# A change to a kernel

A Trainium2 kernel in Tile for eight cores. Each change is traced through the code before it is run; then its result is given, and at the end why.

## The inputs

From the reference program:

~~~python
kernel_name = 'mk_xattn_ffn_d1_seqx_r4_bf0003'
~~~

The reference program's inputs, by name, type and shape, before any split over the cores:

~~~text
x: bfloat16 [32, 112, 256]
ctx_768: bfloat16 [32, 375, 192]
L0_xattn_Wq: bfloat16 [256, 512]
L0_xattn_Wk: bfloat16 [192, 512]
L0_xattn_Wv: bfloat16 [192, 512]
L0_xattn_Wout: bfloat16 [512, 256]
L0_xattn_bout: bfloat16 [256]
L0_ffn_Wr: bfloat16 [256, 8]
L0_ffn_rb: bfloat16 [8]
L0_ffn_W1: bfloat16 [8, 256, 512]
L0_ffn_W2: bfloat16 [8, 512, 256]
L0_ffn_W3: bfloat16 [8, 256, 512]
L0_ffn_Ws1: bfloat16 [256, 512]
L0_ffn_Ws2: bfloat16 [512, 256]
L0_ffn_Ws3: bfloat16 [256, 512]
~~~

## The kernel

This version passes the check below.

~~~python
import concourse.bass as bass
import concourse.tile as tile
from concourse import mybir
from concourse import replica_groups as rg
from concourse import dve_ops
from concourse.masks import make_identity, make_upper_triangular
BF = mybir.dt.bfloat16
F32 = mybir.dt.float32
HF = mybir.dt.float16
ACT = mybir.ActivationFunctionType
ALU = mybir.AluOpType
AX = mybir.AxisListType
NB, T, D, S, C, H, DH = 4, 112, 256, 375, 192, 8, 64
J = 125
TOK = NB * T
E, HID = 8, 512
HT = 2 * T
BIG = 3.0e38
ETS = mybir.EngineType
GENG = [ETS.PE, ETS.Activation, ETS.DVE, ETS.Pool]
SHARD = ("core_a", "core_b", "hbm")
def input_shard_spec():
    return {"x": (SHARD, None, None), "ctx_768": (SHARD, None, None)}
def kernel(tc, ins, outs):
    nc = tc.nc
    x_in, ctx_in = ins["x"], ins["ctx_768"]
    out = outs[0]
    with tc.sbuf_pool(name="const", bufs=1) as cp, tc.sbuf_pool(name="work", bufs=3) as wp:
        x = cp.tile([T, NB, D], BF, name="x")
        ctx = cp.tile([J, NB, 3, C], BF, name="ctx")
        wq = cp.tile([128, 2, 512], BF, name="wq")
        wk = cp.tile([96, 2, 512], BF, name="wk")
        wv = cp.tile([96, 2, 512], BF, name="wv")
        wo = cp.tile([128, 4, D], BF, name="wo")
        cr = ctx_in[:, :, :].rearrange("b (p r) c -> p b r c", r=3)
        nc.sync.dma_start(out=ctx[:, 0:1], in_=cr[:, 0:1])
        nc.scalar.dma_start(out=x[:], in_=x_in[:, :, :].rearrange("b t d -> t b d"))
        nc.sync.dma_start(out=wk[:], in_=ins["L0_xattn_Wk"][:, :].rearrange("(k p) n -> p k n", p=96))
        nc.scalar.dma_start(out=wq[:], in_=ins["L0_xattn_Wq"][:, :].rearrange("(k p) n -> p k n", p=128))
        nc.sync.dma_start(out=wv[:], in_=ins["L0_xattn_Wv"][:, :].rearrange("(k p) n -> p k n", p=96))
        nc.sync.dma_start(out=ctx[:, 1:4], in_=cr[:, 1:4])
        nc.sync.dma_start(out=wo[:], in_=ins["L0_xattn_Wout"][:, :].rearrange("(k p) n -> p k n", p=128))
        ident = cp.tile([128, 128], BF, name="ident")
        w1 = cp.tile([128, 9, 2, HID], BF, name="w1")
        w3 = cp.tile([128, 9, 2, HID], BF, name="w3")
        w2 = cp.tile([128, 9, 4, D], BF, name="w2")
        nc.sync.dma_start(out=w1[:, 8], in_=ins["L0_ffn_Ws1"][:, :].rearrange("(k p) n -> p k n", p=128))
        nc.sync.dma_start(out=w3[:, 8], in_=ins["L0_ffn_Ws3"][:, :].rearrange("(k p) n -> p k n", p=128))
        nc.sync.dma_start(out=w2[:, 8], in_=ins["L0_ffn_Ws2"][:, :].rearrange("(k p) n -> p k n", p=128))
        for e in range(E):
            nc.sync.dma_start(out=w1[:, e], in_=ins["L0_ffn_W1"][e, :, :].rearrange("(k p) n -> p k n", p=128))
            nc.sync.dma_start(out=w3[:, e], in_=ins["L0_ffn_W3"][e, :, :].rearrange("(k p) n -> p k n", p=128))
            nc.sync.dma_start(out=w2[:, e], in_=ins["L0_ffn_W2"][e, :, :].rearrange("(k p) n -> p k n", p=128))
        idh = cp.tile([128, 128], HF, name="idh")
        mhalf = cp.tile([T, NB], F32, name="mhalf")
        qT = cp.tile([128, 4, TOK], HF, name="qT")
        kT = cp.tile([128, 4, NB, S], HF, name="kT")
        v = cp.tile([J, NB, 3, H, DH + 1], HF, name="v")
        ctxT = cp.tile([96, NB, 2, 3, J], BF, name="ctxT")
        xb = cp.tile([T, NB, D], F32, name="xb")
        oT = cp.tile([128, NB, 4, T], HF, name="oT")
        x1 = cp.tile([T, NB, D], F32, name="x1")
        xnT = cp.tile([128, 2, TOK], HF, name="xnT")
        x2T = cp.tile([128, 2, TOK], HF, name="x2T")
        mv = cp.tile([T, 2, NB, 2], F32, name="mv")
        rz = cp.tile([T, NB, 2, 4], F32, name="rz")
        rs = cp.tile([T, 2, NB], F32, name="rs")
        def ln_stats(src, i, b):
            st = wp.tile([T, 6], F32, name="bnst")
            nc.vector.bn_stats(out=st[:], in_=src)
            nc.vector.bn_aggr(out=mv[:, i, b, :], in_=st[:])
        def ln_rstd(i, lo, hi):
            nc.vector.tensor_scalar(out=rs[:, i, lo:hi], in0=mv[:, i, lo:hi, 1], scalar1=1e-5, scalar2=None, op0=ALU.add)
            nc.gpsimd.tensor_tensor(out=rs[:, i, lo:hi], in0=rs[:, i, lo:hi], in1=mhalf[:, 0:hi - lo], op=ALU.pow)
        def ln_apply(dst, src, i, b):
            nc.vector.tensor_scalar(out=dst, in0=src, scalar1=mv[:, i, b, 0:1], scalar2=rs[:, i, b:b + 1], op0=ALU.subtract, op1=ALU.mult)
        xn = cp.tile([T, NB, D], HF, name="xn")
        x2 = cp.tile([128, NB, D], HF, name="x2")
        yT = [cp.tile([128, 2, 704], BF, name=f"yT{i}") for i in range(2)]
        mine = cp.tile([T, NB, D], BF, name="mine")
        every = cp.tile([T, NB, 8, D], BF, name="every")
        orr = out[:, :, :].rearrange("(r b) t d -> t b r d", r=8)
        zz = cp.tile([128, 512], BF, name="zz")
        bout = cp.tile([T, D], BF, name="bout")
        rb = cp.tile([T, E], BF, name="rb")
        wr = cp.tile([128, 2, E], BF, name="wr")
        lt = cp.tile([T, T], BF, name="lt")
        ones = cp.tile([T, 128], BF, name="ones")
        iota1 = cp.tile([128, 256], BF, name="iota1")
        iota8 = cp.tile([T, E], F32, name="iota8")
        sidx = cp.tile([T, 4], F32, name="sidx")
        exs = [cp.tile([J, 3, 2, 4, 128], BF, name=f"ex{i}") for i in range(2)]
        class Half:
            pass
        ybuf = [cp.tile([128, 2, 256], BF, name=f"ye{i}") for i in range(3)]
        hs = []
        for i in range(2):
            q = Half()
            q.i, q.b0, q.t0 = i, 2 * i, i * HT
            q.rkm = cp.tile([128, 2, E], F32, name=f"rkm{i}")
            q.wf = cp.tile([128, 2, E], HF, name=f"wf{i}")
            hs.append(q)
        A, B = hs
        with tc.psum_pool(name="ps", bufs=2) as pp:
            def consts():
                nc.gpsimd.dma_start(out=bout[:], in_=ins["L0_xattn_bout"][:].unsqueeze(0).to_broadcast([T, D]))
                nc.gpsimd.dma_start(out=rb[:], in_=ins["L0_ffn_rb"][:].unsqueeze(0).to_broadcast([T, E]))
                nc.gpsimd.dma_start(out=wr[:], in_=ins["L0_ffn_Wr"][:, :].rearrange("(k p) n -> p k n", p=128))
                make_upper_triangular(nc, lt[:], val=1.0, diag=False)
                nc.gpsimd.memset(ones[:], 1.0)
                nc.gpsimd.iota(iota1[:], pattern=[[1, 256]], base=1, channel_multiplier=0, allow_small_or_imprecise_dtypes=True)
                nc.gpsimd.iota(iota8[:], pattern=[[1, E]], base=0, channel_multiplier=0, allow_small_or_imprecise_dtypes=True)
                nc.gpsimd.iota(sidx[:], pattern=[[T, 4]], base=0, channel_multiplier=1, allow_small_or_imprecise_dtypes=True)
                for t in exs:
                    nc.gpsimd.memset(t[:, :, :, :, T:128], 0.0)
                nc.gpsimd.memset(v[:, :, :, :, DH:DH + 1], 1.0)
                nc.gpsimd.memset(x2[96:128], 0.0)
                for t in ybuf:
                    nc.gpsimd.memset(t[:], 0.0)
                for q in hs:
                    nc.gpsimd.memset(q.rkm[:], 0.0)
                    nc.gpsimd.memset(q.wf[:], 0.0)
            def load_ctx(b, eng="v"):
                pt = pp.tile([96, 2, 3, 128], BF, name="mm")
                for r in range(3):
                    for k in range(2):
                        nc.tensor.transpose(pt[:, k, r, 0:J], ctx[:, b, r, k * 96:(k + 1) * 96], ident[:J, :J])
                (nc.scalar.copy if eng == "a" else nc.vector.tensor_copy)(out=ctxT[:, b], in_=pt[:, :, :, 0:J])
            def kproj(b, m, eng):
                pk = pp.tile([128, S], F32, name="mm")
                for k in range(2):
                    nc.tensor.matmul(pk[:], wk[:, k, m * 128:(m + 1) * 128], ctxT[:, b, k].rearrange("p r j -> p (r j)"), start=k == 0, stop=k == 1)
                if eng == "a":
                    nc.scalar.copy(out=kT[:, m, b, :], in_=pk[:])
                else:
                    nc.vector.tensor_copy(out=kT[:, m, b, :], in_=pk[:])
            def vproj(b, r, eng):
                pv = pp.tile([J, 512], F32, name="mm")
                for k in range(2):
                    nc.tensor.matmul(pv[:], ctxT[:, b, k, r, :], wv[:, k, :], start=k == 0, stop=k == 1)
                src = pv[:].rearrange("p (h d) -> p h d", h=H)
                if eng == "a":
                    nc.scalar.copy(out=v[:, b, r, :, 0:DH], in_=src)
                else:
                    nc.vector.tensor_copy(out=v[:, b, r, :, 0:DH], in_=src)
            def qtrans(h):
                pt = pp.tile([128, 2, HT], HF, name="mm")
                for b in range(2):
                    for k in range(2):
                        nc.tensor.transpose(pt[:, k, b * T:(b + 1) * T], xn[:, 2 * h + b, k * 128:(k + 1) * 128], idh[:T, :T])
                nc.vector.tensor_copy(out=xnT[:, :, h * HT:(h + 1) * HT], in_=pt[:])
            def qproj(h, m, eng):
                hs_ = slice(h * HT, (h + 1) * HT)
                pq = pp.tile([128, HT], F32, name="mm")
                for k in range(2):
                    nc.tensor.matmul(pq[:], wq[:, k, m * 128:(m + 1) * 128], xnT[:, k, hs_], start=k == 0, stop=k == 1)
                (nc.scalar.copy if eng == "a" else nc.vector.tensor_copy)(out=qT[:, m, hs_], in_=pq[:])
            def scores(b, r):
                ex = exs[b % 2]
                if 1:
                    s = pp.tile([J, 2, 512], F32, name="s")
                    for m in range(4):
                        for g in range(2):
                            nc.tensor.matmul(s[:, g, m * T:(m + 1) * T], kT[g * 64:(g + 1) * 64, m, b, r * J:(r + 1) * J],
                                             qT[g * 64:(g + 1) * 64, m, b * T:(b + 1) * T], start=True, stop=True)
                    nc.scalar.activation(out=ex[:, r, :, :, 0:T], in_=s[:, :, 0:4 * T].rearrange("p g (m t) -> p g m t", m=4), func=ACT.Exp, scale=0.125)
            def av(b):
                ex = exs[b % 2]
                po = pp.tile([128, 2, 4, 128], F32, name="po", bufs=1)
                for m in range(4):
                    for g in range(2):
                        for r in range(3):
                            nc.tensor.matmul(po[:, g, m, 0:DH + 1], ex[:, r, g, m, :], v[:, b, r, 2 * m + g, :], start=r == 0, stop=r == 2)
                pos_[b] = po
            def norm(b):
                po = pos_[b]
                nc.vector.reciprocal(out=rz[:, b], in_=po[0:T, :, :, DH])
                o = wp.tile([T, 4, 2, DH], HF, name="o", bufs=2)
                nc.vector.tensor_tensor(out=o[:].rearrange("p m g d -> p g m d"), in0=po[0:T, :, :, 0:DH],
                                        in1=rz[:, b].unsqueeze(3).to_broadcast([T, 2, 4, DH]), op=ALU.mult)
                os_[b] = o
            def otrans(b):
                pt = pp.tile([128, 4, T], HF, name="mm")
                for m in range(4):
                    nc.tensor.transpose(pt[:, m, :], os_[b][:, m].rearrange("p g d -> p (g d)"), idh[:T, :T])
                nc.vector.tensor_copy(out=oT[:, b], in_=pt[:])
            os_, pos_ = {}, {}
            def oproj(b):
                px = pp.tile([T, D], F32, name="mm")
                for m in range(4):
                    nc.tensor.matmul(px[:], oT[:, b, m, :], wo[:, m, :], start=m == 0, stop=m == 3)
                nc.vector.tensor_tensor(out=x1[:, b, :], in0=px[:], in1=xb[:, b, :], op=ALU.add)
            def stats2(b):
                ln_stats(x1[:, b, :], 1, b)
                ln_rstd(1, b, b + 1)
            def ln2(b):
                ln_apply(x2[0:T, b, :], x1[:, b, :], 1, b)
            def x2t(b, eng="v"):
                pt = pp.tile([128, 2, T], HF, name="mm")
                for k in range(2):
                    nc.tensor.transpose(pt[:, k, :], x2[0:T, b, k * 128:(k + 1) * 128], idh[:T, :T])
                (nc.scalar.copy if eng == "a" else nc.vector.tensor_copy)(out=x2T[:, :, b * T:(b + 1) * T], in_=pt[:])
            def ptile(shape, dt=F32):
                return pp.tile(shape, dt, name="mm")
            def safe1(q):
                z = rz[:, q.b0:q.b0 + 2].rearrange("p b g m -> p (b g m)")
                lo = wp.tile([T, 16], BF, name="lo", bufs=1)
                q.cok = wp.tile([T, 16], BF, name="cok", bufs=1)
                nc.vector.tensor_scalar(out=lo[:], in0=z, scalar1=1e-30, scalar2=None, op0=ALU.is_ge)
                nc.vector.scalar_tensor_tensor(out=q.cok[:], in0=z, scalar=1e20, in1=lo[:], op0=ALU.is_le, op1=ALU.mult)
            def safe2(q):
                pc = ptile([1, 16])
                nc.tensor.matmul(pc[:], ones[:, 0:1], q.cok[:], start=True, stop=True)
                q.cnt = wp.tile([1, 1], mybir.dt.int32, name="cnt")
                with nc.allow_low_precision(reason="a count up to 1792"):
                    nc.vector.tensor_reduce(out=q.cnt[:], in_=pc[:], axis=AX.X, op=ALU.add)
            def guard(q):
                _, vals = nc.values_load_multi_w_load_instructions(q.cnt[:], engines=GENG, min_val=0, max_val=16 * T,
                                                                   skip_runtime_bounds_check_because="a sum of 16 x 112 zeros and ones")
                with tc.If(vals[0] < 16 * T, preferred_fallthrough_block=False):
                    for b in (q.b0, q.b0 + 1):
                        exact(b)
                    if q.i:
                        w = wp.tile([1, 1], F32, name="f")
                        nc.scalar.activation(out=w[:], in_=x1[0:1, 0, 0:1], func=ACT.Silu)
            def exact(b):
                p, pn = (mine[:, 2 * i:2 * i + 2, :].rearrange("p b d -> p (b d)")[:, 0:S] for i in range(2))
                pT = yT[1][0:J, 0, 0:3 * T].rearrange("p (r t) -> p r t", r=3)
                of = yT[1][:, 1, 0:4 * T].rearrange("p (m t) -> p m t", m=4)
                for m in range(4):
                    for g in range(2):
                        gs = slice(g * 64, (g + 1) * 64)
                        ps = ptile([T, S])
                        nc.tensor.matmul(ps[:], qT[gs, m, b * T:(b + 1) * T], kT[gs, m, b, :], start=True, stop=True)
                        f = wp.tile([T, 4], F32, name="f")
                        nc.vector.tensor_reduce(out=f[:, 0:1], in_=ps[:], axis=AX.X, op=ALU.max)
                        nc.vector.tensor_scalar(out=f[:, 1:2], in0=f[:, 0:1], scalar1=-0.125, scalar2=None, op0=ALU.mult)
                        nc.scalar.activation(out=p, in_=ps[:], func=ACT.Exp, bias=f[:, 1:2], scale=0.125, accum_out=f[:, 2:3])
                        nc.vector.reciprocal(out=f[:, 3:4], in_=f[:, 2:3])
                        nc.vector.tensor_scalar(out=pn, in0=p, scalar1=f[:, 3:4], scalar2=None, op0=ALU.mult)
                        pt = ptile([J, 3, T], BF)
                        for r in range(3):
                            nc.tensor.transpose(pt[:, r], pn[:, r * J:(r + 1) * J], ident[:T, :T])
                        nc.scalar.copy(out=pT, in_=pt[:])
                        po = ptile([64, T])
                        for r in range(3):
                            nc.tensor.matmul(po[:], v[:, b, r, 2 * m + g, 0:DH], pT[:, r], start=r == 0, stop=r == 2)
                        nc.scalar.copy(out=of[gs, m], in_=po[:])
                px = ptile([T, D])
                for m in range(4):
                    nc.tensor.matmul(px[:], of[:, m], wo[:, m, :], start=m == 0, stop=m == 3)
                nc.vector.tensor_tensor(out=x1[:, b, :], in0=px[:], in1=xb[:, b, :], op=ALU.add)
                stats2(b)
                ln2(b)
                x2t(b)
            def route1(q):
                q.pl = ptile([T, 2, E])
                for b in range(2):
                    for k in range(2):
                        nc.tensor.matmul(q.pl[:, b, :], x2T[:, k, q.t0 + b * T:q.t0 + (b + 1) * T], wr[:, k, :], start=k == 0, stop=k == 1)
                sel = wp.tile([T, 2, E], F32, name="sel")
                lg = wp.tile([T, 2, E], F32, name="lg", bufs=1)
                yield
                nc.vector.scalar_tensor_tensor(out=sel[:], in0=q.pl[:], scalar=0.0625, in1=rb[:].unsqueeze(1).to_broadcast([T, 2, E]), op0=ALU.mult, op1=ALU.add)
                nc.scalar.copy(out=lg[:], in_=q.pl[:])
                mx = wp.tile([T, 2, 8], F32, name="mx")
                ix = wp.tile([T, 2, 8], mybir.dt.uint32, name="ix")
                yield
                for b in range(2):
                    nc.vector.max(out=mx[:, b], in_=sel[:, b])
                yield
                for b in range(2):
                    nc.vector.max_index(out=ix[:, b], in_max=mx[:, b], in_values=sel[:, b])
                yield
                idx = wp.tile([T, 2, 2], F32, name="idx")
                nc.vector.tensor_copy(out=idx[:].rearrange("p k b -> p b k"), in_=ix[:, :, 0:2])
                yield
                G = wp.tile([T, 2, 2, 2, E], BF, name="G")
                q.G = G
                i8 = iota8[:].unsqueeze(1).to_broadcast([T, 4, E])
                ib = idx[:].rearrange("p k b -> p (k b)").unsqueeze(2).to_broadcast([T, 4, E])
                for k in range(2):
                    i8 = iota8[:].unsqueeze(1).to_broadcast([T, 2, E])
                    ib = idx[:, k].unsqueeze(2).to_broadcast([T, 2, E])
                    nc.vector.tensor_tensor(out=G[:, k, 0], in0=i8, in1=ib, op=ALU.is_equal)
                    nc.vector.tensor_tensor(out=G[:, k, 1], in0=i8, in1=ib, op=ALU.is_gt)
                yield
                q.M = wp.tile([T, 2, 2, E], BF, name="M")
                nc.vector.tensor_tensor(out=q.M[:], in0=G[:, 0], in1=G[:, 1], op=ALU.add)
                q.df = wp.tile([T, 2, E], F32, name="df")
                t2 = wp.tile([T, 2, E], F32, name="t2")
                dl = q.dl = wp.tile([T, 2], F32, name="dl")
                nc.vector.tensor_tensor(out=q.df[:], in0=G[:, 0, 0], in1=G[:, 1, 0], op=ALU.subtract)
                yield
                nc.vector.tensor_tensor(out=t2[:], in0=q.df[:], in1=lg[:], op=ALU.mult)
                yield
                nc.vector.tensor_reduce(out=dl[:], in_=t2[:], axis=AX.X, op=ALU.add)
            def shapes(q, h):
                ns = q.ns
                if 1:
                    nc.tensor.move_shape(q.sp[h:h + 4], [[(1, n)] for n in ns[h:h + 4]])
                    nc.vector.move_shape(q.sv[h:h + 4], [[(1, n)] for n in ns[h:h + 4]])
                    nc.scalar.move_shape(q.sa[h:h + 4], [[(1, n), (256, 2)] for n in ns[h:h + 4]])
                    nc.scalar.move_shape(q.sb[h:h + 4], [[(1, n), (256, 4)] for n in ns[h:h + 4]])
                    nc.vector.move_shape(q.sw[h:h + 4], [[(1, n), (256, 2)] for n in ns[h:h + 4]])
            def route2(q):
                M = q.M
                rk = ptile([128, 4, 2 * E])
                q.rk = rk
                cn = rk[:, 2, :].rearrange("p (s e) -> p s e", s=2)
                for b in range(2):
                    nc.tensor.matmul(cn, ones[:], M[:, :, b, :], start=b == 0, stop=b == 1)
                nc.tensor.matmul(rk[0:T, 0, 0:E], lt[:], M[:, 0, 0, :], start=True, stop=True)
                nc.tensor.matmul(rk[0:T, 0, E:2 * E], lt[:], M[:, 0, 1, :], start=True, stop=False)
                nc.tensor.matmul(rk[0:T, 0, E:2 * E], ones[:, 0:T], M[:, 0, 0, :], start=False, stop=True)
                ci = wp.tile([1, 2, E], mybir.dt.int32, name="ci")
                nc.vector.tensor_scalar(out=ci[:, 0], in0=rk[0:1, 2, 0:E], scalar1=1.0, scalar2=None, op0=ALU.max)
                nc.vector.tensor_copy(out=ci[:, 1], in_=rk[0:1, 2, E:2 * E])
                q.ci = ci
                nc.vector.scalar_tensor_tensor(out=q.rkm[0:T], in0=rk[0:T, 0, :].rearrange("p (b e) -> p b e", b=2), scalar=1.0, in1=M[:, 0], op0=ALU.add, op1=ALU.mult)
                q.pos = wp.tile([T, 2, E], F32, name="pos")
                offc = wp.tile([T, E], F32, name="offc")
                nc.vector.tensor_copy(out=offc[:], in_=rk[0:T, 2, E:2 * E])
                nc.vector.tensor_tensor(out=q.pos[:], in0=rk[0:T, 0, :].rearrange("p (b e) -> p b e", b=2), in1=offc[:].unsqueeze(1).to_broadcast([T, 2, E]), op=ALU.add)
            def route3(q):
                q.th = wp.tile([T, 2], F32, name="th")
                nc.scalar.activation(out=q.th[:], in_=q.dl[:], func=ACT.Tanh, scale=0.03125)
                t2 = wp.tile([T, 2, E], F32, name="t2")
                nc.vector.tensor_tensor(out=t2[:], in0=q.df[:], in1=q.th[:].unsqueeze(2).to_broadcast([T, 2, E]), op=ALU.mult)
                nc.vector.tensor_tensor(out=q.wf[0:T], in0=t2[:], in1=q.M[:, 0], op=ALU.add)
            def late_regs(q):
                _, v4 = nc.values_load_multi_w_load_instructions(q.ci[:, 1, 4:8], engines=[ETS.DVE], min_val=0, max_val=2 * HT,
                                                                 skip_runtime_bounds_check_because="a prefix sum of counts of 448 slots")
                q.offv = {5: v4[1], 7: v4[3]}
            def regs(q):
                q.offv = {}
                ci = q.ci
                _, ns = nc.values_load_multi_w_load_instructions(ci[:, 0], engines=[ETS.PE, ETS.Activation, ETS.DVE], min_val=1, max_val=HT,
                                                                 skip_runtime_bounds_check_because="a count of tokens, at least 1")
                _, q.off = nc.values_load_multi_w_load_instructions(ci[:, 1], engines=[ETS.Pool], min_val=0, max_val=2 * HT,
                                                                   skip_runtime_bounds_check_because="a prefix sum of counts of 448 slots")
                s0 = q.i * E
                q.sp = [nc.tensor.shape_register(s0 + e) for e in range(E)]
                q.sa = [nc.scalar.shape_register(s0 + e) for e in range(E)]
                q.sb = [nc.scalar.shape_register(16 + s0 + e) for e in range(E)]
                q.sv = [nc.vector.shape_register(s0 + e) for e in range(E)]
                q.sw = [nc.vector.shape_register(16 + s0 + e) for e in range(E)]
                q.ns = ns
            def places(q):
                pk = wp.tile([T, 2, 2, E], F32, name="pk")
                for k in range(2):
                    nc.vector.tensor_tensor(out=pk[:, k], in0=q.G[:, k, 0], in1=q.pos[:], op=ALU.mult)
                pkr = wp.tile([T, 4], F32, name="pkr")
                nc.vector.tensor_reduce(out=pkr[:], in_=pk[:].rearrange("p k b e -> p (k b) e"), axis=AX.X, op=ALU.add)
                pkh = wp.tile([T, 4], HF, name="pkh")
                nc.vector.tensor_copy(out=pkh[:], in_=pkr[:])
                yield
                pr = ptile([128, 4, T])
                for j in range(4):
                    nc.tensor.matmul(pr[:, j], pkh[:, j:j + 1].to_broadcast([T, 128]), idh[0:T, 0:T], start=True, stop=True)
                prs = wp.tile([T, 2, HT], HF, name="prs", bufs=1)
                nc.scalar.copy(out=prs[:].rearrange("p k t -> p (k t)"), in_=pr[0:T].rearrange("p j t -> p (j t)"))
                yield
                eq = wp.tile([T, 2, 4, HT], HF, name="eq", bufs=1)
                q.PT = wp.tile([T, 4, HT], HF, name="PT", bufs=2)
                for c in range(4):
                    for k in range(2):
                        nc.vector.tensor_scalar(out=eq[:, k, c], in0=prs[:, k], scalar1=sidx[:, c:c + 1], scalar2=None, op0=ALU.is_equal)
                    (nc.vector if q.i else nc.gpsimd).tensor_tensor(out=q.PT[:, c], in0=eq[:, 0, c], in1=eq[:, 1, c], op=ALU.add)
                    yield
            def shared_up(q, pr, defer=False):
                if pr == 0:
                    q.hTs = wp.tile([128, 4, 256], BF, name="hTs", bufs=2)
                hT = q.hTs
                if 1:
                    pt = pp.tile([128, 2, 2, 256], F32, name="s")
                    for i, w in ((0, w3), (1, w1)):
                        for j in range(2):
                            m = pr * 2 + j
                            for k in range(2):
                                nc.tensor.matmul(pt[:, i, j, 0:HT], w[:, 8, k, m * 128:(m + 1) * 128], x2T[:, k, q.t0:q.t0 + HT], start=k == 0, stop=k == 1)
                    sl = wp.tile([128, 2, 256], BF, name="sl")
                    nc.scalar.activation(out=sl[:, :, 0:HT], in_=pt[:, 0, :, 0:HT], func=ACT.Silu)
                    mul = lambda: nc.vector.tensor_tensor(out=hT[:, pr * 2:pr * 2 + 2, 0:HT], in0=pt[:, 1, :, 0:HT], in1=sl[:, :, 0:HT], op=ALU.mult)
                    return mul if defer else mul()
            def shared_down(q, b):
                hT = q.hTs
                if 1:
                    py = ptile([T, D])
                    for m in range(4):
                        nc.tensor.matmul(py[:], hT[:, m, b * T:(b + 1) * T], w2[:, 8, m, :], start=m == 0, stop=m == 3)
                    nc.vector.tensor_tensor(out=x1[:, q.b0 + b, :], in0=py[:], in1=x1[:, q.b0 + b, :], op=ALU.add)
            st = {}
            def pick(q, e):
                sv = q.sv[e]
                P = wp.tile([128, 2, 256], BF, name="P", bufs=4)
                st[q.i, e] = P
                for b in range(2):
                    nc.vector.tensor_scalar(out=P[:, b, 0:HT].shape_from_register(sv), in0=iota1[:, 0:HT].shape_from_register(sv),
                                            scalar1=q.rkm[:, b, e:e + 1], scalar2=None, op0=ALU.is_equal)
            def gather(q, e):
                sp, sa3 = q.sp[e], q.sb[e]
                P = st[q.i, e]
                g = pp.tile([128, 4, 256], F32, name="po", bufs=1)
                for c in range(2):
                    for b in range(2):
                        nc.tensor.matmul(g[:, c, 0:HT].shape_from_register(sp), x2[:, q.b0 + b, c * 128:(c + 1) * 128], P[:, b, 0:HT].shape_from_register(sp),
                                         start=b == 0, stop=b == 1)
                for i in range(2):
                    for b in range(2):
                        nc.tensor.matmul(g[:, 2 + i, 0:HT].shape_from_register(sp), q.wf[:, b, e:e + 1].to_broadcast([128, 128]), P[:, b, 0:HT].shape_from_register(sp),
                                         start=b == 0, stop=b == 1)
                xg = wp.tile([128, 4, 256], BF, name="xg", bufs=5)
                nc.scalar.activation(out=xg[:, :, 0:HT].shape_from_register(sa3), in_=g[:, :, 0:HT].shape_from_register(sa3), func=ACT.Copy)
                st[q.i, e] = [xg, None]
            def up(q, e, pr):
                sp, sa, sw = q.sp[e], q.sa[e], q.sw[e]
                xg = st[q.i, e][0]
                if pr == 0:
                    st[q.i, e][1] = wp.tile([128, 4, 256], BF, name="hT", bufs=4)
                hT = st[q.i, e][1]
                pt = pp.tile([128, 2, 2, 256], F32, name="s")
                for i, w in ((0, w3), (1, w1)):
                    for j in range(2):
                        m = pr * 2 + j
                        for k in range(2):
                            nc.tensor.matmul(pt[:, i, j, 0:HT].shape_from_register(sp), w[:, e, k, m * 128:(m + 1) * 128],
                                             xg[:, k, 0:HT].shape_from_register(sp), start=k == 0, stop=k == 1)
                sl = wp.tile([128, 2, 256], BF, name="sl")
                nc.scalar.activation(out=sl[:, :, 0:HT].shape_from_register(sa), in_=pt[:, 0, :, 0:HT].shape_from_register(sa), func=ACT.Silu)
                nc.vector.custom_op(dve_ops.TENSOR_MUL_SAT, out=hT[:, pr * 2:pr * 2 + 2, 0:HT].shape_from_register(sw), in0=pt[:, 1, :, 0:HT].shape_from_register(sw),
                                    in1=sl[:, :, 0:HT].shape_from_register(sw), s0=BIG, s1=-BIG)
            def down(q, e):
                sp, sv = q.sp[e], q.sv[e]
                xg, hT = st.pop((q.i, e))
                y = ptile([128, 2, 256])
                for c in range(2):
                    for m in range(4):
                        nc.tensor.matmul(y[:, c, 0:HT].shape_from_register(sp), w2[:, e, m, c * 128:(c + 1) * 128], hT[:, m, 0:HT].shape_from_register(sp),
                                         start=m == 0, stop=m == 3)
                ye = ybuf[(q.i * E + e) % len(ybuf)]
                nc.vector.custom_op(dve_ops.TENSOR_MUL_SAT, out=ye[:, :, 0:HT].shape_from_register(q.sw[e]), in0=y[:, :, 0:HT].shape_from_register(q.sw[e]),
                                    in1=xg[:, 2:4, 0:HT].shape_from_register(q.sw[e]), s0=BIG, s1=-BIG)
                if e in q.offv:
                    nc.vector.tensor_copy(out=yT[q.i][:, :, bass.ds(q.offv[e], HT)], in_=ye[:, :, 0:HT])
                else:
                    nc.gpsimd.tensor_copy(out=yT[q.i][:, :, bass.ds(q.off[e], HT)], in_=ye[:, :, 0:HT])
            def combine(q, cc):
                ys = wp.tile([T, 4, D], BF, name="ys", bufs=1)
                for h in range(2):
                    pt = ptile([T, 2, D], BF)
                    for c in range(2):
                        for k in range(2):
                            nc.tensor.transpose(pt[:, c, k * 128:(k + 1) * 128], yT[q.i][:, k, (2 * h + c) * T:(2 * h + c + 1) * T], ident[:])
                    if h == 0:
                        nc.scalar.copy(out=ys[:, 0:2], in_=pt[:])
                    else:
                        nc.vector.tensor_copy(out=ys[:, 2:4], in_=pt[:])
                yield
                for b in range(2):
                    py = ptile([T, D])
                    for c in range(4):
                        nc.tensor.matmul(py[:], q.PT[:, c, b * T:(b + 1) * T], ys[:, c, :], start=c == 0, stop=c == 3)
                    bb = q.b0 + b
                    nc.vector.scalar_tensor_tensor(out=mine[:, bb], in0=py[:], scalar=0.5, in1=x1[:, bb, :], op0=ALU.mult, op1=ALU.add)
                    yield
            def send(cc, bs):
                for arm in tc.SwitchCoreId([ETS.Pool, ETS.SP]):
                    rank = arm.logical % 8
                    pas = [rg.PhysicalAddress.from_phys(rg.logical_to_physical_core_id(arm.logical - rank + r, arm.node_id_4), node_id=arm.node_id_4) for r in range(8)]
                    masks = [rg.get_dma_mask_from_physical(p.phys, pas[0].phys) for p in pas]
                    for b in bs:
                        cc.remote_dma(every[:, b, rank], mine[:, b], remote_sem=cc.sems[b], pid=pas[0].pnc, routing_id=pas[0].rid, dma_engine_mask=masks[rank])
                    if rank == 0:
                        for b in bs:
                            cc.wait_inc(cc.sems[b], sum(bin(m).count("1") for m in masks), acquire=[every[:, b]])
                            nc.sync.dma_start(out=orr[:, b], in_=every[:, b])
            def warm(n, cols=512, tag="mm"):
                pd = pp.tile([128, 1024] if tag == "s" else [128, 512], F32, name=tag)
                for _ in range(n):
                    nc.tensor.matmul(pd[:, 0:cols], zz[:, 0:128], zz[:, 0:cols], start=True, stop=True)
            def attention():
                make_identity(nc, ident[:])
                nc.gpsimd.memset(mhalf[:], -0.5)
                nc.vector.memset(zz[:], 0.0)
                nc.vector.tensor_copy(out=idh[:], in_=ident[:])
                warm(5)
                load_ctx(0)
                warm(2)
                for b in range(2):
                    ln_stats(x[:, b, :], 0, b)
                ln_rstd(0, 0, 2)
                for b in range(2, NB):
                    ln_stats(x[:, b, :], 0, b)
                ln_rstd(0, 2, NB)
                for b in range(2):
                    ln_apply(xn[:, b, :], x[:, b, :], 0, b)
                consts()
                for m in range(4):
                    kproj(0, m, "a")
                    warm(1, tag="s")
                vproj(0, 0, "a")
                qtrans(0)
                vproj(0, 1, "a")
                warm(1, tag="s")
                for m in range(4):
                    qproj(0, m, "a" if m % 2 else "v")
                for b in range(2, NB):
                    ln_apply(xn[:, b, :], x[:, b, :], 0, b)
                load_ctx(1)
                nc.gpsimd.tensor_tensor(out=xb[:], in0=x[:], in1=bout[:].unsqueeze(1).to_broadcast([T, NB, D]), op=ALU.add)
                scores(0, 0)
                scores(0, 1)
                ra = route1(A)
                def ra1(k):
                    for _ in range(k):
                        next(ra, None)
                for b in range(3):
                    kproj(b + 1, 0, "v")
                    if b:
                        ln2(b - 1)
                    kproj(b + 1, 1, "a")
                    if b == 0:
                        scores(0, 2)
                        vproj(0, 2, "a")
                    kproj(b + 1, 2, "v")
                    if b:
                        av(b)
                        norm(b)
                    kproj(b + 1, 3, "a")
                    if b:
                        x2t(b - 1, "a")
                    if b == 2:
                        warm(2, tag="s")
                        guard(A)
                        ra1(1)
                        warm(2, tag="s")
                    if b < 2:
                        load_ctx(b + 2)
                    if b == 0:
                        qtrans(1)
                        av(0)
                        norm(0)
                    scores(b + 1, 0)
                    vproj(b + 1, 0, "v")
                    if b == 2:
                        ra1(4)
                    if b == 1:
                        safe1(A)
                    if b == 0:
                        qproj(1, 0, "v")
                        qproj(1, 1, "v")
                    otrans(b)
                    scores(b + 1, 1)
                    vproj(b + 1, 1, "a")
                    if b == 2:
                        ra1(2)
                    oproj(b)
                    if b == 0:
                        qproj(1, 2, "v")
                        qproj(1, 3, "v")
                    stats2(b)
                    if b == 1:
                        safe2(A)
                    if b == 2:
                        ra1(9)
                        route2(A)
                    scores(b + 1, 2)
                    vproj(b + 1, 2, "a")
            def ffn(cc):
                rb_ = route1(B)
                def rb1(k):
                    for _ in range(k):
                        next(rb_, None)
                ln2(2)
                av(3)
                norm(3)
                route3(A)
                tw = wp.tile([1, 1], F32, name="f")
                nc.scalar.activation(out=tw[:], in_=x1[0:1, 0, 0:1], func=ACT.Silu)
                regs(A)
                shapes(A, 0)
                x2t(2, "a")
                mul0 = shared_up(A, 0, True)
                pick(A, 0)
                otrans(3)
                mul0()
                gather(A, 0)
                mul1 = shared_up(A, 1, True)
                oproj(3)
                stats2(3)
                pick(A, 1)
                mul1()
                gather(A, 1)
                safe1(B)
                ln2(3)
                shapes(A, 4)
                items = [(A, 0), (A, 1), (B, -1)] + [(A, e) for e in range(2, E)] + [(B, e) for e in range(E)]
                n = len(items)
                pa, pb, ca, cb = places(A), places(B), combine(A, cc), combine(B, cc)
                def go_up(i, pr):
                    if i < n:
                        q, e = items[i]
                        shared_up(q, pr) if e < 0 else up(q, e, pr)
                def go_pick(i):
                    if i < n and items[i][1] >= 0:
                        pick(*items[i])
                def go_gather(i):
                    if i < n and items[i][1] >= 0:
                        gather(*items[i])
                def go_down(i):
                    if i >= 0:
                        q, e = items[i]
                        if e < 0:
                            shared_down(q, 0)
                            shared_down(q, 1)
                        else:
                            down(q, e)
                def nx(g, k=1):
                    return lambda: [next(g, None) for _ in range(k)]
                mid = {2: [nx(rb_, 2)], 3: [nx(rb_, 2)]}
                pre = {0: [lambda: x2t(3, "a"), lambda: safe2(B)], 2: [nx(rb_, 2)], 3: [nx(rb_, 9)],
                       4: [nx(pa)], 5: [nx(pa)], 6: [nx(pa)], 7: [nx(pa)], 8: [nx(pa), lambda: shapes(B, 4)], 9: [nx(pa), nx(pb)], 10: [nx(pb)], 11: [nx(pb)],
                       12: [nx(pb)], 13: [nx(pb)], 14: [nx(pb)]}
                post = {0: [lambda: shared_down(A, 0)], 1: [lambda: guard(B), nx(rb_)], 2: [lambda: shared_down(A, 1)], 4: [lambda: route3(B), lambda: route2(B)],
                        5: [lambda: regs(B), lambda: shapes(B, 0)],
                        12: [nx(ca)], 13: [nx(ca)], 14: [nx(ca), lambda: late_regs(B)], 15: [lambda: send(cc, (0, 1))]}
                def run(table, i):
                    for f in table.get(i, ()):
                        f()
                for i in range(n + 2):
                    go_up(i, 0)
                    go_pick(i + 3)
                    run(mid, i)
                    go_up(i, 1)
                    go_gather(i + 2)
                    run(pre, i)
                    go_down(i - 2)
                    if i >= 15:
                        warm(1)
                    run(post, i)
                warm(3)
                for _ in cb:
                    pass
            with tc.collective(replica_groups=[list(range(8))], shared_outs=[every[:]], sems=NB) as cc:
                with tc.manual_schedule(engines={ETS.PE, ETS.Activation, ETS.DVE, ETS.Pool}):
                    attention()
                    ffn(cc)
                send(cc, (2, 3))
~~~

## The check

Each version is built for the chip and then run in the instruction-level simulator with its race detector on. The run must end, and the outputs must be finite and agree with the reference within bounds. A version can fail by a data race, a semaphore race, a deadlock, NaN or inf, wrong values, a read of memory that it has not written, or a refusal by the build. The simulator fills memory that was never written with NaN and refuses most reads of bytes that still belong to an earlier tile. Tile gives a tile its slot at its first write; tiles of one tag take their slots in the order in which the code first writes them, while other ready work may be reordered; a deadlock over slots is found when the kernel is built.

## Change 1, to the kernel above

~~~diff
--- before.py
+++ after.py
@@ -99,6 +99,12 @@
             q.i, q.b0, q.t0 = i, 2 * i, i * HT
             q.rkm = cp.tile([128, 2, E], F32, name=f"rkm{i}")
             q.wf = cp.tile([128, 2, E], HF, name=f"wf{i}")
+            q.ns, q.offv = {}, {}
+            q.sp = [nc.tensor.shape_register(i * E + e) for e in range(E)]
+            q.sa = [nc.scalar.shape_register(i * E + e) for e in range(E)]
+            q.sb = [nc.scalar.shape_register(16 + i * E + e) for e in range(E)]
+            q.sv = [nc.vector.shape_register(i * E + e) for e in range(E)]
+            q.sw = [nc.vector.shape_register(16 + i * E + e) for e in range(E)]
             hs.append(q)
         A, B = hs
         with tc.psum_pool(name="ps", bufs=2) as pp:
@@ -295,14 +301,6 @@
                 nc.vector.tensor_tensor(out=t2[:], in0=q.df[:], in1=lg[:], op=ALU.mult)
                 yield
                 nc.vector.tensor_reduce(out=dl[:], in_=t2[:], axis=AX.X, op=ALU.add)
-            def shapes(q, h):
-                ns = q.ns
-                if 1:
-                    nc.tensor.move_shape(q.sp[h:h + 4], [[(1, n)] for n in ns[h:h + 4]])
-                    nc.vector.move_shape(q.sv[h:h + 4], [[(1, n)] for n in ns[h:h + 4]])
-                    nc.scalar.move_shape(q.sa[h:h + 4], [[(1, n), (256, 2)] for n in ns[h:h + 4]])
-                    nc.scalar.move_shape(q.sb[h:h + 4], [[(1, n), (256, 4)] for n in ns[h:h + 4]])
-                    nc.vector.move_shape(q.sw[h:h + 4], [[(1, n), (256, 2)] for n in ns[h:h + 4]])
             def route2(q):
                 M = q.M
                 rk = ptile([128, 4, 2 * E])
@@ -332,20 +330,25 @@
                 _, v4 = nc.values_load_multi_w_load_instructions(q.ci[:, 1, 4:8], engines=[ETS.DVE], min_val=0, max_val=2 * HT,
                                                                  skip_runtime_bounds_check_because="a prefix sum of counts of 448 slots")
                 q.offv = {5: v4[1], 7: v4[3]}
-            def regs(q):
-                q.offv = {}
-                ci = q.ci
-                _, ns = nc.values_load_multi_w_load_instructions(ci[:, 0], engines=[ETS.PE, ETS.Activation, ETS.DVE], min_val=1, max_val=HT,
-                                                                 skip_runtime_bounds_check_because="a count of tokens, at least 1")
-                _, q.off = nc.values_load_multi_w_load_instructions(ci[:, 1], engines=[ETS.Pool], min_val=0, max_val=2 * HT,
-                                                                   skip_runtime_bounds_check_because="a prefix sum of counts of 448 slots")
-                s0 = q.i * E
-                q.sp = [nc.tensor.shape_register(s0 + e) for e in range(E)]
-                q.sa = [nc.scalar.shape_register(s0 + e) for e in range(E)]
-                q.sb = [nc.scalar.shape_register(16 + s0 + e) for e in range(E)]
-                q.sv = [nc.vector.shape_register(s0 + e) for e in range(E)]
-                q.sw = [nc.vector.shape_register(16 + s0 + e) for e in range(E)]
-                q.ns = ns
+            def regs(q, engs):
+                why = "a count of tokens, at least 1, or a prefix sum of counts of 448 slots"
+                for e in engs:
+                    if e == ETS.Pool:
+                        _, q.off = nc.values_load_multi_w_load_instructions(q.ci[:, 1], engines=[e], min_val=0, max_val=2 * HT, skip_runtime_bounds_check_because=why)
+                    else:
+                        _, q.ns[e] = nc.values_load_multi_w_load_instructions(q.ci[:, 0], engines=[e], min_val=1, max_val=HT, skip_runtime_bounds_check_because=why)
+            def shapes(q, h, engs):
+                r = slice(h, h + 4)
+                for e in engs:
+                    ns = q.ns[e][r]
+                    if e == ETS.PE:
+                        nc.tensor.move_shape(q.sp[r], [[(1, n)] for n in ns])
+                    elif e == ETS.DVE:
+                        nc.vector.move_shape(q.sv[r], [[(1, n)] for n in ns])
+                        nc.vector.move_shape(q.sw[r], [[(1, n), (256, 2)] for n in ns])
+                    else:
+                        nc.scalar.move_shape(q.sa[r], [[(1, n), (256, 2)] for n in ns])
+                        nc.scalar.move_shape(q.sb[r], [[(1, n), (256, 4)] for n in ns])
             def places(q):
                 pk = wp.tile([T, 2, 2, E], F32, name="pk")
                 for k in range(2):
@@ -366,7 +369,7 @@
                 for c in range(4):
                     for k in range(2):
                         nc.vector.tensor_scalar(out=eq[:, k, c], in0=prs[:, k], scalar1=sidx[:, c:c + 1], scalar2=None, op0=ALU.is_equal)
-                    (nc.vector if q.i else nc.gpsimd).tensor_tensor(out=q.PT[:, c], in0=eq[:, 0, c], in1=eq[:, 1, c], op=ALU.add)
+                    (nc.vector if q.i and c > 1 else nc.gpsimd).tensor_tensor(out=q.PT[:, c], in0=eq[:, 0, c], in1=eq[:, 1, c], op=ALU.add)
                     yield
             def shared_up(q, pr, defer=False):
                 if pr == 0:
@@ -456,7 +459,7 @@
                         nc.scalar.copy(out=ys[:, 0:2], in_=pt[:])
                     else:
                         nc.vector.tensor_copy(out=ys[:, 2:4], in_=pt[:])
-                yield
+                    yield
                 for b in range(2):
                     py = ptile([T, D])
                     for c in range(4):
@@ -573,29 +576,32 @@
                     for _ in range(k):
                         next(rb_, None)
                 ln2(2)
+                tw = wp.tile([1, 1], F32, name="f")
+                nc.scalar.activation(out=tw[:], in_=x1[0:1, 0, 0:1], func=ACT.Silu)
+                regs(A, [ETS.DVE, ETS.Activation, ETS.Pool])
+                shapes(A, 0, [ETS.DVE, ETS.Activation])
                 av(3)
                 norm(3)
                 route3(A)
-                tw = wp.tile([1, 1], F32, name="f")
-                nc.scalar.activation(out=tw[:], in_=x1[0:1, 0, 0:1], func=ACT.Silu)
-                regs(A)
-                shapes(A, 0)
                 x2t(2, "a")
+                pick(A, 0)
                 mul0 = shared_up(A, 0, True)
-                pick(A, 0)
                 otrans(3)
+                regs(A, [ETS.PE])
+                shapes(A, 0, [ETS.PE])
                 mul0()
                 gather(A, 0)
+                pick(A, 1)
+                oproj(3)
                 mul1 = shared_up(A, 1, True)
-                oproj(3)
                 stats2(3)
-                pick(A, 1)
+                gather(A, 1)
                 mul1()
-                gather(A, 1)
                 safe1(B)
                 ln2(3)
-                shapes(A, 4)
-                items = [(A, 0), (A, 1), (B, -1)] + [(A, e) for e in range(2, E)] + [(B, e) for e in range(E)]
+                pick(A, 2)
+                shapes(A, 4, [ETS.DVE, ETS.Activation, ETS.PE])
+                items = [(A, 0), (A, 1), (A, 2), (B, -1)] + [(A, e) for e in range(3, E)] + [(B, e) for e in range(E)]
                 n = len(items)
                 pa, pb, ca, cb = places(A), places(B), combine(A, cc), combine(B, cc)
                 def go_up(i, pr):
@@ -618,13 +624,14 @@
                             down(q, e)
                 def nx(g, k=1):
                     return lambda: [next(g, None) for _ in range(k)]
-                mid = {2: [nx(rb_, 2)], 3: [nx(rb_, 2)]}
-                pre = {0: [lambda: x2t(3, "a"), lambda: safe2(B)], 2: [nx(rb_, 2)], 3: [nx(rb_, 9)],
-                       4: [nx(pa)], 5: [nx(pa)], 6: [nx(pa)], 7: [nx(pa)], 8: [nx(pa), lambda: shapes(B, 4)], 9: [nx(pa), nx(pb)], 10: [nx(pb)], 11: [nx(pb)],
+                AL = [ETS.DVE, ETS.Activation, ETS.PE]
+                mid = {2: [nx(rb_, 3)], 3: [nx(rb_, 9)]}
+                pre = {0: [lambda: x2t(3, "a"), lambda: safe2(B)], 2: [nx(rb_, 3)],
+                       5: [nx(pa)], 6: [nx(pa)], 7: [nx(pa)], 8: [nx(pa), lambda: shapes(B, 4, AL)], 9: [nx(pa), nx(pb)], 10: [nx(pa), nx(pb)], 11: [nx(pb)],
                        12: [nx(pb)], 13: [nx(pb)], 14: [nx(pb)]}
-                post = {0: [lambda: shared_down(A, 0)], 1: [lambda: guard(B), nx(rb_)], 2: [lambda: shared_down(A, 1)], 4: [lambda: route3(B), lambda: route2(B)],
-                        5: [lambda: regs(B), lambda: shapes(B, 0)],
-                        12: [nx(ca)], 13: [nx(ca)], 14: [nx(ca), lambda: late_regs(B)], 15: [lambda: send(cc, (0, 1))]}
+                post = {0: [lambda: shared_down(A, 0)], 1: [lambda: guard(B)], 3: [lambda: route3(B), lambda: route2(B)], 4: [lambda: shared_down(A, 1)],
+                        5: [lambda: regs(B, AL + [ETS.Pool]), lambda: shapes(B, 0, AL)],
+                        11: [nx(ca)], 12: [nx(ca)], 13: [nx(ca)], 14: [nx(ca), lambda: late_regs(B)], 15: [nx(ca), lambda: send(cc, (0, 1))]}
                 def run(table, i):
                     for f in table.get(i, ()):
                         f()
~~~

### Trace

1. Hunks in order.
 - `Half` setup: `q.ns, q.offv = {}, {}` and the shape-register handles `q.sp, q.sa, q.sb, q.sv, q.sw` are made at construction, with indices `i*E+e` and `16+i*E+e`.
 - The old `shapes` is removed. `regs(q, engs)` and `shapes(q, h, engs)` now act per engine, and `q.ns` is keyed by engine.
 - `places`: for B, chunks 0 and 1 of `q.PT` move to Pool.
 - `combine`: the yield moves inside the `h` loop.
 - `ffn` prologue: `tw`, register loads, picks, gathers and `shared_up(A, 1)` are reordered; `pick(A, 2)` is added; the items are reordered.
 - Tables: new trip numbers for `rb_`, `pa`, `ca`, `route2/3(B)` and `shared_down(A, 1)`.

2. Shape-register indices. Old: `s0 = q.i * E`, then `s0 + e` and `16 + s0 + e`. New: the same, 0..7 for A and 8..15 for B, with 16..23 and 24..31 for the second set on ACT and DVE. No index collides within an engine. `q.offv` is `{}` for both halves until `late_regs(B)`, which runs at post 14. `down` first tests `e in q.offv` at trip 2. Every name is bound before use.

3. Is each `q.ns[e]` present before `shapes` reads it? For A, `regs(A, [DVE, Activation, Pool])` precedes `shapes(A, 0, [DVE, Activation])`, and `regs(A, [PE])` precedes `shapes(A, 0, [PE])`. `shapes(A, 4, [DVE, Activation, PE])` follows both. For B, `regs(B, AL + [Pool])` precedes `shapes(B, 0, AL)` in post 5, and `shapes(B, 4, AL)` sits in pre 8. `q.off` comes from the Pool branch. The source `q.ci` is written by `route2(A)` at b == 2 of `attention`, and for B at post 3. Single-engine loads already occur in `late_regs`. Both move and user are on the engine that loaded the value, and 8 values per engine are loaded, as before.

4. Is each shape register set before its user? `pick(A,0)` uses `sv[0]`, set just above on DVE. `gather(A,0)` uses `sp[0]`, set by `shapes(A, 0, [PE])` directly before `mul0()`, and `sb[0]`, set earlier on ACT. `pick(A,1)`, `gather(A,1)` and `pick(A,2)` use entries 1 and 2. Between `x2t(2)` and `regs(A, [PE])` the PE runs only `shared_up` and `otrans`, with static shapes. Entry 4 of A is first used by `pick` at trip 2, after `shapes(A, 4, ...)`. All closed.

5. Item indices. New list: 0..2 = A0..A2, 3 = (B,-1), 4..8 = A3..A7, 9..16 = B0..B7; n = 17 as before.
 - Trip 0: `go_pick(3)` skips; `go_gather(2)` takes A2, whose P comes from the added `pick(A, 2)`.
 - Trip 1: pick A3; `go_gather(3)` skips.
 - Trip 2: pick A4, gather A3.
 - Trip 6: pick B0, after post 5 set B's registers; trip 7 gathers it.
 - Trip 10: pick B4, after pre 8.
 - Trip 18: down B7, after `late_regs`.
 No `st` key is read before it is set.

6. Work slots. P has `bufs=4`: at most P0, P1, P2 exist before the loop and the first two are read by gathers. xg has `bufs=5`: at trip i the gather of i+2 comes before the down of i-2, so items i-2..i+2 make five at most. hT has 4 and needs three. `hTs` has `bufs=2`: A's copy now lives to post 4 while B's is written at trip 3; two tiles, two slots.

7. PSUM slots in the prologue. Could the reorder make PE wait on something behind itself? `av(3)` takes the single "po" slot after `norm(2)`; `gather(A,0)` needs `norm(3)`, earlier on DVE; `gather(A,1)` needs the ACT copy of `gather(A,0)`, earlier on ACT. On "s", `shared_up(A,0)` and `shared_up(A,1)` follow score tiles whose Exp is earlier on ACT. Trip 0's `up` needs `mul0`, already written; its second half needs `mul1`, which stands after `gather(A,1)` but before the loop. On DVE nothing before `mul1` depends on PE work after it: `oproj(3)` and `stats2(3)` need only earlier matmuls. The order has no cycle.

8. Moved `tw`. It reads `x1[0:1, 0, 0:1]`, written by `oproj(0)`. Its Silu precedes `route3(A)`'s Tanh; the Trainium skill says the compiler back end places a table load before every activation that needs one, so order changes cost only.

9. `route1(B)`: nine steps. Mid 2 runs 1-3, pre 2 runs 4-6, mid 3's nine runs 7-9. `q.pl` is written in step 1 and read in step 2, in the same lambda, so its "mm" slot is not held across another "mm" tile. Post 3's `route3(B)` and `route2(B)` then find `q.dl`, `q.df`, `q.M`. `route1(B)` starts after `guard(B)` at post 1, so a rewritten `x2T` is seen, and `x2t(3)` ran in pre 0. `shared_up(B)` at trip 3 and `shared_down(B)` at trip 5 also follow the guard.

10. `places`: six working steps. `pa` runs at 5,6,7,8,9,10 = 6. `pb` runs at 9..14 = 6. Now `pa` and `pb` overlap at 9 and 10, while `prs` and `eq` have `bufs=1`. Does B take `prs` while A still has a reader to come? At 10 the list is `nx(pa), nx(pb)`: A's step 6 emits its last `prs` readers and then B's step 2 writes `prs`. B's `eq` first write is at 11, after A's final Pool add was issued at 10. DVE waits for that Pool add, and Pool's earlier work depends only on earlier DVE work. No cycle, only tracked waits.

11. Pool adds for B. `q.PT[:, c]` for c = 0,1 on Pool and 2,3 on DVE touch disjoint columns; operands are fp16 SBUF tiles, the kind A's half already gives Pool. No PSUM operand. The reader is `combine(B)` after trip 18, behind all six steps; Tile supplies the semaphores across Pool and PE.

12. `combine(A)`: steps are h0, h1, b0, b1, then end. `ca` runs at 11,12,13,14,15. Is `yT[0]` complete at 11? A7 is item 8, down at trip 10, before post 11. `q.PT` of A is complete at pre 10, needed at 13. `x1[:, 1]` gets its shared part at post 4, read at 14. `mine[:, 1]` is written at 14, and `send(cc, (0, 1))` is at 15. Nothing is short. `ys` with `bufs=1` frees after 14; B's use is after the loop, where `for _ in cb` drains every step. Each `pt` is copied out within its step.

13. Scratch in `exact`: `mine` and `yT[1]` are used at post 1; real writes to them come at trips 13 and 11. Closed.

14. Weighing. Every moved producer still precedes its readers, generator counts match their new yields, and one-buffer tags change hands in code order. The riskiest new access is B's write of `prs`/`eq` while A's `places` is finishing; the order `10: [nx(pa), nx(pb)]` closes it. The remaining doubt is the builder's handling of per-engine register values, whose body is not printed. The forecast is a pass.

Verdict before the run: it passes the check (chance of passing: 88 in 100).

### Result

The version passed the check.

## Why change 1 passed

A near version read memory that it had not written, or went out of bounds:

~~~text
concourse.bass_interp.WorkerFailure: Worker process crashed during simulation: 1 (exit code 1), 2 (exit code 1), 3 (exit code 1), 4 (exit code 1), 5 (exit code 1), 6 (exit code 1), 7 (exit code 1), 8 (exit code 1)
Worker 1 raised RuntimeError: Attempt to read data for sbuf tensor PT_2199 (id: 191) accessed memory that's uninitialized
(The other workers' errors are in this exception's `raised`, and on stderr.)
~~~

From that version to this one:

~~~diff
--- before.py
+++ after.py
@@ -628,5 +628,5 @@
                 mid = {2: [nx(rb_, 3)], 3: [nx(rb_, 9)]}
                 pre = {0: [lambda: x2t(3, "a"), lambda: safe2(B)], 2: [nx(rb_, 3)],
-                       5: [nx(pa)], 6: [nx(pa)], 7: [nx(pa)], 8: [nx(pa), lambda: shapes(B, 4, AL)], 9: [nx(pa), nx(pb)], 10: [nx(pb)], 11: [nx(pb)],
+                       5: [nx(pa)], 6: [nx(pa)], 7: [nx(pa)], 8: [nx(pa), lambda: shapes(B, 4, AL)], 9: [nx(pa), nx(pb)], 10: [nx(pa), nx(pb)], 11: [nx(pb)],
                        12: [nx(pb)], 13: [nx(pb)], 14: [nx(pb)]}
                 post = {0: [lambda: shared_down(A, 0)], 1: [lambda: guard(B)], 3: [lambda: route3(B), lambda: route2(B)], 4: [lambda: shared_down(A, 1)],
~~~

The weak place is the trip count of `places(A)`. The rule comes from the code: each `next` runs the generator to its next `yield`. The first call makes `pkh`, the second `prs`, and calls three to six write `q.PT[:, 0]` to `q.PT[:, 3]`, so `pa` needs six calls.

The change drops the old call at trip 4, leaving 5 to 9, and restores a sixth through `10: [nx(pa), nx(pb)]`. `combine(A)` first reads `q.PT` on its third call, at post 13, as `q.PT[:, c, b * T:(b + 1) * T]` for c = 0..3. By then all four chunks are written.

The near version had only `nx(pb)` at 10. Its five calls end after chunk 2, nothing else resumes `pa`, and the c = 3 matmul reads a chunk no instruction wrote. The message names `PT_2199` as uninitialized. It does not name the half, but the count does: `pb` ran at 9 to 14, six calls, in both versions, so A's tile is meant.

In the kernel before the change `pa` ran at 4 to 9, also six.

On a chip. No chip run of this version is shown, and a pass in the simulator leaves that open.

The trace in hindsight. Step 10 decided it by counting six working steps against calls at 5 to 10, and step 12 tied that to the reader: `q.PT` complete at pre 10, needed at 13. Step 14 named the handover of `prs` and `eq` as the riskiest access; the near run shows that the same table entry also guards the last chunk of `q.PT`, which steps 10 and 12 had already counted. The doubt left in step 14, the builder's handling of per-engine register values with its body not printed, is settled for the build and the simulator by the pass.

To carry over. When a change moves the calls that resume a generator between trips, count its yields against the calls left, and check that the call which writes the last slice of a tile comes before the first reader of that slice.
